# A change to a kernel

A Trainium2 kernel in raw Bass. Each change is traced through the code before it is run; then its result is given, and at the end why.

## The inputs

From the reference program:

~~~python
kernel_name = 'mk_decoder_preln_d2_seqx_r4_122df2'
~~~

The reference program's inputs, by name, type and shape:

~~~text
x: float32 [4, 512, 512]
fside_BxS2xS2_0: float32 [4, 512, 512]
ctx_1024: float32 [4, 512, 256]
fside_BxSx2_0: float32 [4, 512, 2]
L0_attn_conv_w: float32 [512, 1, 4]
L0_attn_conv_b: float32 [512]
L0_attn_xproj_w: float32 [160, 512]
L0_attn_dtproj_w: float32 [512, 128]
L0_attn_dtproj_b: float32 [512]
L0_attn_A_log: float32 [512, 16]
L0_attn_D_skip: float32 [512]
L0_ffn_W_router: float32 [512, 8]
L0_ffn_We_gate: float32 [8, 512, 352]
L0_ffn_We_up: float32 [8, 512, 352]
L0_ffn_We_down: float32 [8, 352, 512]
L0_ffn_Ws_gate: float32 [512, 704]
L0_ffn_Ws_up: float32 [512, 704]
L0_ffn_Ws_down: float32 [704, 512]
L1_attn_Wq: float32 [512, 2048]
L1_attn_Wk: float32 [512, 2048]
L1_attn_Wv: float32 [512, 2048]
L1_attn_conv_q_w: float32 [2048, 4]
L1_attn_conv_q_b: float32 [2048]
L1_attn_conv_k_w: float32 [2048, 4]
L1_attn_conv_k_b: float32 [2048]
L1_attn_conv_v_w: float32 [2048, 4]
L1_attn_conv_v_b: float32 [2048]
L1_attn_Wfa: float32 [512, 128]
L1_attn_Wfb: float32 [128, 2048]
L1_attn_A_log: float32 [16]
L1_attn_dt_bias: float32 [2048]
L1_attn_Wb: float32 [512, 16]
L1_attn_Wga: float32 [512, 128]
L1_attn_Wgb: float32 [128, 2048]
L1_attn_o_norm_w: float32 [128]
L1_attn_Wo: float32 [2048, 512]
L1_xattn_Wq: float32 [512, 512]
L1_xattn_Wkv: float32 [256, 1024]
L1_xattn_Wout: float32 [512, 512]
L1_xattn_bout: float32 [512]
L1_ffn_w1: float32 [1408, 512]
L1_ffn_w2: float32 [1408, 512]
L1_ffn_w3: float32 [512, 1408]
~~~

## The kernel

This version passes the check below. Parts that the changes do not touch are left out, as marked.

~~~python
from contextlib import ExitStack
import concourse.bass as bass
from concourse import mybir
F32 = mybir.dt.float32
BF16 = mybir.dt.bfloat16
U32 = mybir.dt.uint32
U16 = mybir.dt.uint16
ALU = mybir.AluOpType
ACT = mybir.ActivationFunctionType
AX = mybir.AxisListType.X
P = 128
B, S, D = 4, 512, 512
T = B * S
NT = T // P
DT = D // P
# ... lines 16 to 22 left out
    def sb(self, name, shape, dt=F32):
        return self.enter_context(self.nc.sbuf_tensor(f"{self.phase}_{name}", shape, dt))
    def ps(self, name, shape, dt=F32):
        return self.enter_context(self.nc.psum_tensor(f"{self.phase}_{name}", shape, dt))
    def sem(self, name):
        return self.nc.alloc_semaphore(f"{self.phase}_{name}")
# ... lines 29 to 136 left out
STATE, RANK, TAPS = 16, 128, 4
def selective_scan_layer(nc, g):
    with Scope(nc, "scan") as outer:
        hT = outer.sb("hT", [P, DT, T])
# ... lines 141 to 195 left out
            w_loaded = sc.sem("w_loaded")
# ... lines 197 to 283 left out
            steps = sc.sb("steps", [P, S])
# ... lines 285 to 355 left out
                        last = dve.tensor_scalar(d_diag[:, k, :], g["ident"][:], d_skip[:, k:k + 1], None, ALU.mult)
# ... lines 357 to 363 left out
                        def add(k):
                            xs = g["x"][:, bass.ds(b * TPB, TPB), k * P:(k + 1) * P]
                            dve.wait_ge(y_turned, b * DT + k + 1)
                            dve.tensor_tensor(xs, yT_ps[k % 2][:], xs, ALU.add).then_inc(y_added, 1)
# ... lines 368 to 387 left out
                        def turn(k):
                            i = b * DT + k
                            pe.wait_ge(y_copied, 2 + i + 1)
                            pe.wait_ge(y_added, i + 1)
                            for t in range(TPB):
                                last = pe.transpose(yT_ps[k % 2][:, t, :], y[:, k % 2, t * P:(t + 1) * P], g["ident"][:])
                            last.then_inc(y_turned, 1)
# ... lines 395 to 407 left out
def smooth_quant_layer(nc, g):
    with Scope(nc, "sq_h") as outer:
        hT = outer.sb("hT", [P, DT, T])
        layer_norm(nc, g, "sq", hT)
        KT = (DT, INNER // P)
# ... lines 413 to 424 left out
            qT = [sc.sb("xqT", [P, DT, S], BF16), sc.sb("wqT", [P, DT, S], BF16)]
# ... lines 426 to 428 left out
            silu = sc.sb("silu", [P, KT[1], S])
            up = sc.sb("up", [P, KT[1], S])
            actT = sc.sb("actT", [P, KT[1], S])
            back = sc.sb("back", [P, S])
# ... lines 433 to 435 left out
            w_loaded = sc.sem("w_loaded")
# ... lines 437 to 448 left out
            silu_done = sc.sem("silu_done")
# ... lines 450 to 597 left out
        hT = outer.sb("hT", [P, DT, T])
# ... lines 599 to 673 left out
            silu = sc.sb("silu", [P, 2, S])
# ... lines 675 to 680 left out
            silu_done = sc.sem("silu_done")
            act_done = sc.sem("act_done")
            out_done = sc.sem("out_done")
            out_added = sc.sem("out_added")
# ... lines 685 to 751 left out
                        def add(c):
                            for t in range(TPB):
                                i = c * TPB + t
                                dve.wait_ge(out_done, 2 * PER + (e * B + c) * TPB + t + 1)
                                dve.scalar_tensor_tensor(g["x"][:, i, :], out_ps[t][:], combine[:, i, bass.ds(e, 1)],
                                                         g["x"][:, i, :], ALU.mult, ALU.add).then_inc(out_added, 1)
# ... lines 758 to 763 left out
HEADS, K = 16, 128
L2_EPS, O_EPS = 1e-6, 1e-5
CHUNK = P
CHUNKS = S // CHUNK
HALVES = [1, 2, 4, 8, 16, 32, 64]
# ... lines 769 to 771 left out
        hT = outer.sb("hT", [P, DT, T])
        faT = outer.sb("faT", [P, T])
# ... lines 774 to 778 left out
def low_rank(nc, g, hT, faT, gaT, neg_a):
    with Scope(nc, "low") as sc:
# ... lines 781 to 783 left out
        beta = sc.sb("beta", [HEADS, T])
# ... lines 785 to 787 left out
        w_loaded = sc.sem("w_loaded")
# ... lines 789 to 794 left out
        with nc.Block() as block:
# ... lines 796 to 825 left out
            def _(dve):
                dve.wait_ge(a_exp, 1)
                dve.tensor_scalar(neg_a[:], neg_a[:], -1.0, None, ALU.mult)
                for c in range(B):
                    dve.wait_ge(f_done, c + 1)
                    dve.tensor_copy(faT[:, c * S:(c + 1) * S], f_ps[c % 2][:]).then_inc(copied, 1)
                    dve.tensor_copy(gaT[:, c * S:(c + 1) * S], g_ps[c % 2][:]).then_inc(copied, 1)
def delta_heads(nc, g, hT, faT, gaT, neg_a):
    NL = len(HALVES)
    PAD = TAPS - 1
    N = HEADS * B
    with Scope(nc, "delta_rule") as sc:
# ... lines 838 to 841 left out
        head_params = sc.sb("head_params", [P, 8])
        o_norm = sc.sb("o_norm", [P, 1])
        eps = sc.sb("eps", [P, 3])
        w_qkv = [sc.sb(f"w{i}", [P, DT, K]) for i in range(3)]
# ... lines 846 to 852 stand in the diff
        raw = [sc.sb(f"raw{i}", [P, PAD + S]) for i in range(3)]
        qkv = [[sc.sb(f"qkv{i}_{j}", [P, S]) for i in range(3)] for j in range(2)]
        q_n, k_n, vb = zip(*qkv)
        square = [raw[0][:, PAD:PAD + S], raw[1][:, PAD:PAD + S]]
        inv_norm = [sc.sb(f"inv_norm{i}", [P, S]) for i in range(2)]
        kb = sc.sb("kb", [P, S])
# ... lines 859 to 868 left out
        v_rows = [sc.sb(f"v_rows{j}", [P, CHUNKS, K]) for j in range(2)]
        gate = [sc.sb(f"gate{j}", [P, S]) for j in range(2)]
        QT = [sc.sb(f"QT{j}", [P, CHUNKS, CHUNK]) for j in range(2)]
        L_small = [sc.sb(f"L_small{j}", [P, CHUNKS, CHUNK]) for j in range(2)]
        L_large = [sc.sb(f"L_large{j}", [P, CHUNKS, CHUNK]) for j in range(2)]
        kb_state = [sc.sb(f"kb_state{j}", [P, S]) for j in range(2)]
        q_state = [sc.sb(f"q_state{j}", [P, S]) for j in range(2)]
        k_rows = [sc.sb(f"k_rows{j}", [P, CHUNKS, K]) for j in range(2)]
# ... lines 877 to 884 stand in the diff
        o_square = sc.sb("o_square", [P, S])
        o_inv = o_square
        o_gated = sc.sb("o_gated", [P, S])
        proj_ps = [sc.ps(f"proj{i}", [P, CHUNKS, CHUNK]) for i in range(2)]
        level_ps = [sc.ps(f"level{i}", [P, CHUNKS, CHUNK]) for i in range(2)]
# ... lines 890 to 892 left out
        out_ps = [seq_ps[:].rearrange("p a b -> p (a b)"), o_ps[:]]
# ... lines 894 to 896 left out
        eps_made = sc.sem("eps_made")
        w_loaded = sc.sem("w_loaded")
        wg_loaded = sc.sem("wg_loaded")
        wo_loaded = sc.sem("wo_loaded")
        beta_loaded = sc.sem("beta_loaded")
# ... lines 902 to 908 stand in the diff
        u1_done = sc.sem("u1_done")
# ... lines 910 to 913 left out
        vb_done = sc.sem("vb_done")
        q_normed = sc.sem("q_normed")
        k_normed = sc.sem("k_normed")
# ... lines 917 to 921 left out
        level_read = sc.sem("level_read")
# ... lines 923 to 931 left out
        to_state = sc.sem("to_state")
# ... lines 933 to 936 left out
        o_ready = sc.sem("o_ready")
# ... lines 938 to 954 stand in the diff
                 (13, "WT", "W", None, COPY_A, 4, 5),
                 (15, "R", "WT", "L_large", COPY_A, 5, 5),
                 (15, "RT", "L_large", "WT", COPY_V, 5, 5),
                 (17, "W", "RT", "W", SUB, 6, 6),
# ... lines 959 to 968 left out
        def flat(ap):
            return ap[:].rearrange("p a b -> p (a b)")
# ... lines 971 to 974 left out
        def pipeline(engine, *stages):
            def step(h, b, of):
                for s in range(SLOTS):
                    for d in reversed(of):
                        stages[d](s, h + (b - d) // B, (b - d) % B)
            depth = len(stages)
            for b in range(B):
                step(0, b, [d for d in range(depth) if d <= b])
            with engine.Fori(1, HEADS) as h:
                for b in range(B):
                    step(h, b, range(depth))
            for b in range(depth - 1):
                step(HEADS, b, range(b + 1, depth))
# ... lines 988 to 994 stand in the diff
                for i, name in enumerate("qkv"):
                    w, bias = ((g["conv_q_w"], g["conv_q_b"]), (g["conv_k_w"], g["conv_k_b"]), (g["conv_v_w"], g["conv_v_b"]))[i]
                    sp.dma_start(conv_w[i][:], w.rearrange("(h p) j -> p h j", p=P)).then_inc(params_loaded, 16)
                    sp.dma_start(conv_b[i][:], bias).then_inc(params_loaded, 16)
                sp.dma_start(dt_bias[:], g["dt_bias"]).then_inc(params_loaded, 16)
# ... lines 1000 to 1014 stand in the diff
                            sp.dma_start(w_gb[:], g["kda_wgb"][:, bass.ds(h * K, K)]).then_inc(wg_loaded, 16)
                        elif b == 2:
                            if later:
                                sp.wait_ge(out_done, TPB * B * h)
                            sp.dma_start(w_o[:], g["kda_wo"][bass.ds(h * K, K), :]).then_inc(wo_loaded, 16)
                load_head(0, False)
                with sp.Fori(1, HEADS) as h:
                    load_head(h, True)
                sp.wait_ge(params_loaded, 16 * 8)
                sp.wait_ge(w_loaded, 64 * HEADS)
                sp.wait_ge(wg_loaded, 16 * HEADS)
                sp.wait_ge(wo_loaded, 16 * HEADS)
                sp.wait_ge(beta_loaded, 16 * N)
            @block.gpsimd
            def _(pool):
                pool.memset(level_mask[:], 1.0)
                for j in range(2):
                    for buf in (QT[j], L_small[j], L_large[j]):
# ... lines 1033 to 1037 left out
                for i, s in enumerate(HALVES):
# ... lines 1039 to 1042 left out
                    pool.affine_select(out=m, in_=m, compare_op=ALU.is_ge, fill=0.0, base=s - 1,
                                       pattern=[[0, CHUNKS], [2 * s, CHUNK // (2 * s)], [0, s]], channel_multiplier=-1)
                pool.drain()
# ... lines 1046 to 1057 stand in the diff
                        i = (slot - LEVEL_SLOT) // 2
                        s = HALVES[i]
                        first = halves(suffix[:], s, 0)
                        if i > 0:
                            pool.wait_ge(suffix_done, NL * n + i)
                            if i == 1:
                                pool.wait_ge(k_normed, n + 1)
                            pool.wait_ge(level_done, (NL + 1) * n + i)
                            pool.tensor_tensor(halves(k_first[:, i % 2, :], s, 0), halves(k_n[p][:], s, 0), first,
                                               ALU.mult).then_inc(k_ready, 1)
                            pool.wait_ge(k_ready, (NL - 1) * n + i)
                            pool.wait_ge(prefix_done, NL * n + i)
# ... lines 1070 to 1073 left out
                        pool.tensor_tensor(first, first, whole_second, ALU.mult).then_inc(suffix_done, 1)
                    elif slot == STATE_SLOT:
                        pool.wait_ge(suffix_done, NL * (n + 1))
                        pool.wait_ge(proj_read, PROJ * n)
                        pool.tensor_tensor(k_state[:], k_n[p][:], suffix[:], ALU.mult).then_inc(k_state_done, 1)
                        pool.wait_ge(prefix_done, NL * (n + 1))
                        pool.tensor_tensor(kb_state[p][:], kb[:], prefix[:], ALU.mult)
# ... lines 1081 to 1089 stand in the diff
                act.wait_ge(masks_made, 1)
                act.wait_ge(eps_made, 1)
                act.wait_ge(act_params_made, 1)
                def front(slot, h, b):
                    n, p = h * B + b, b % 2
                    if slot == 0 and b == 0:
                        act.drain()
                        act.activation(head_params[:], act_params[:, h, :], ACT.Copy)
                        act.drain()
                    if slot == 0:
                        act.wait_ge(proj_done, PROJ * n + DECAY + 1)
# ... lines 1101 to 1121 stand in the diff
                        act.activation(inv_norm[0][:], flat(bank(Q_NORM, p)), ACT.Ln, bias=eps[:, 0:1],
# ... lines 1123 to 1137 stand in the diff
                            act.wait_ge(o_ready, n - 1)
                        act.activation(gate[p][:], flat(bank(GATE, p)), ACT.Sigmoid).then_inc(proj_read, 1)
                def middle(slot, h, b):
                    n, p = h * B + b, b % 2
# ... lines 1142 to 1147 stand in the diff
                            act.activation(inv[name][:], inv_ps[i % 2][:], ACT.Copy).then_inc(inv_copied, 1)
                def back(slot, h, b):
                    n = h * B + b
                    if slot < 3 * CHUNKS and slot % 3 == 1:
                        c = slot // 3
                        act.wait_ge(vd_done, CHUNKS * n + c + 1)
                        act.wait_ge(to_state, CHUNKS * n + c)
                        act.activation(vd[:], seq_ps[:, 1, :], ACT.Copy).then_inc(vd_copied, 1)
                    elif slot == SQUARE_SLOT:
# ... lines 1157 to 1166 stand in the diff
            @block.vector
            def _(dve):
# ... lines 1169 to 1178 left out
                def front(slot, h, b):
                    n, p = h * B + b, b % 2
                    def take(i):
# ... lines 1182 to 1187 left out
                        last.then_inc(level_read, 1)
# ... lines 1189 to 1194 left out
                    if slot == 0:
                        dve.wait_ge(proj_read, PROJ * n + DECAY + 1)
                        dve.scalar_tensor_tensor(az[:], z[:], -1.0, z[:], ALU.mult, ALU.max).then_inc(abs_done, 1)
                        dve.wait_ge(exp_done, n + 1)
# ... lines 1199 to 1227 stand in the diff
                        dve.wait_ge(q_normed, n + 1)
                        second_halves(0)
                    elif LEVEL_SLOT <= slot < LEVEL_SLOT + 2 * NL and (slot - LEVEL_SLOT) % 2 == 0:
                        i = (slot - LEVEL_SLOT) // 2
                        whole_first = halves(prefix[:], HALVES[i], 0)[:, :, HALVES[i] - 1:HALVES[i]].to_broadcast([P, S // (2 * HALVES[i]), HALVES[i]])
                        dve.wait_ge(suffix_done, NL * n + i + 1)
                        dve.wait_ge(level_done, (NL + 1) * n + i + 1)
                        if i == 0 and not first_steps(n):
                            dve.wait_ge(to_state, CHUNKS * (n - 1))
# ... lines 1237 to 1240 left out
                        if i == 0:
                            dve.copy_predicated(QT[p][:], diag_bits, level_ps[0][:]).then_inc(level_read, 1)
# ... lines 1243 to 1249 left out
                def middle(slot, h, b):
                    n, p = h * B + b, b % 2
                    for i, (at, name, left, right, by, _, _) in enumerate(steps):
                        if at == slot and by != COPY_A:
                            dve.wait_ge(inv_done, NS * n + i + 1)
                            if by == COPY_V:
                                dve.tensor_copy(inv[name][:], inv_ps[i % 2][:]).then_inc(inv_added, 1)
                            else:
                                dve.tensor_tensor(X[p][:], X[p][:], inv_ps[i % 2][:],
                                                  ALU.add if by == ADD else ALU.subtract).then_inc(inv_added, 1)
                def back(slot, h, b):
# ... lines 1261 to 1281 left out
                    elif slot > OUT_SLOT and (slot - OUT_SLOT) % 2 == 1 and slot < OUT_SLOT + 2 * TPB:
                        t = (slot - OUT_SLOT) // 2
                        xr = g["x"][:, b * TPB + t, :]
                        dve.wait_ge(out_done, TPB * n + t + 1)
                        dve.tensor_tensor(xr, xr, out_ps[t % 2], ALU.add).then_inc(out_added, 1)
                pipeline(dve, front, middle, back)
            @block.tensor
            def _(pe):
                pe.wait_ge(masks_made, 1)
                def free_bank(i, n, p):
                    before = PROJ * n + i - 1
                    if not (first_steps(n) and before <= 0):
                        pe.wait_ge(proj_read, before)
                    return bank(i, p)
# ... lines 1296 to 1312 stand in the diff
                    elif slot == GATE_SLOT:
# ... lines 1314 to 1324 stand in the diff
                        for c in range(CHUNKS):
                            at = slice(c * CHUNK, (c + 1) * CHUNK)
                            last = pe.matmul(level_ps[0][:, c, :], k_n[p][:, at], q_n[p][:, at], start=True, stop=True)
                        last.then_inc(level_done, 1)
                    if LEVEL_SLOT <= slot < LEVEL_SLOT + 2 * NL and (slot - LEVEL_SLOT) % 2 == 0:
                        i = (slot - LEVEL_SLOT) // 2
# ... lines 1331 to 1336 stand in the diff
                            last = pe.matmul(level_ps[(i + 1) % 2][:, c, :], left,
                                             qb_second[:, i % 2, c, :, :].rearrange("p j m -> p (j m)"), start=True, stop=True)
                        last.then_inc(level_done, 1)
                def middle(slot, h, b):
                    n, p = h * B + b, b % 2
                    if slot == 0:
                        pe.wait_ge(k_state_done, n + 1)
                        to = free_bank(K_ROWS, n, p)
# ... lines 1345 to 1350 stand in the diff
                                pe.wait_ge(state_ops_done, n + 1)
                                pe.wait_ge(level_read, (NL + 1) * (n + 1))
# ... lines 1353 to 1361 left out
                def back(slot, h, b):
# ... lines 1363 to 1396 left out
X_HEADS, X_DIM, CTX_DIM = 32, 16, 256
# ... lines 1398 to 1400 left out
PART_PAIRS = [(a, b) for a in range(PARTS) for b in range(PARTS) if a + b < 2 * PARTS - 2]
# ... lines 1402 to 1411 left out
            hT = inner.sb("hT", [P, DT, T])
# ... lines 1413 to 1460 left out
        wq = sc.sb("wq", [P, DT, D])
# ... lines 1462 to 1472 left out
        w_loaded = sc.sem("w_loaded")
# ... lines 1474 to 1476 left out
        v_copied = sc.sem("v_copied")
# ... lines 1478 to 1609 left out
    N = B * DT
# ... lines 1611 to 1622 left out
        out_ps = sc.ps("out_ps", [P, S])
# ... lines 1624 to 1640 left out
        def steps(engine, step):
            for j in range(H):
                step(0, j, j == 0, False)
            with engine.Fori(1, N - 1) as n:
                for j in range(H):
                    step(n, j, False, False)
            for j in range(H):
                step(N - 1, j, False, j == H - 1)
# ... lines 1649 to 1693 left out
                def turn(n, j, i):
                    m = n * H + j
                    pe.wait_ge(exp_done, TPB + TPB * (m + 1))
                    pe.wait_ge((even_copied, odd_copied)[i % 2], 2 * m + i // 2)
                    for q in range(TPB):
                        last = pe.transpose(turned[i % 2][:, q, :], probs[:, j % 2, q, i * P:(i + 1) * P], g["ident"][:])
                    last.then_inc(probs_turned, 1)
# ... lines 1701 to 1711 left out
                def step(n, j, first, last):
                    before = (n, j - 1) if j else (n - 1, H - 1)
                    if first:
                        score(n, j)
                    if not last:
                        score(*((n, j + 1) if j + 1 < H else (n + 1, 0)))
                    for i in range(TPB):
                        turn(n, j, i)
                        if i % 2 == 1 and not first:
                            weigh(*before, i - 1)
                            weigh(*before, i)
                    if last:
                        for i in range(TPB):
                            weigh(n, j, i)
# ... lines 1726 to 1735 left out
                def step(n, j, first, last):
                    m = n * H + j
                    if first:
                        for i in range(TPB):
                            maximum(n, j, i)
                    for i in range(TPB):
                        if not last:
                            maximum(*((n, j + 1) if j + 1 < H else (n + 1, 0)), i)
                        if i % 2 == 1:
                            dve.wait_ge(probs_turned, TPB * m + i + 1)
                            dve.tensor_copy(probsT[:, j % 2, i, :], turned[1][:].rearrange("p a b -> p (a b)")).then_inc(odd_copied, 1)
                    dve.tensor_copy(sums_flat[:, n, j, :], head_sums[:, j % 2, :]).then_inc(sums_copied, 1)
                    if j == 0 and not first:
                        copy_out(n - 1)
                    if last:
                        copy_out(n)
# ... lines 1752 to 1760 left out
                def step(n, j, first, last):
                    m = n * H + j
                    if first:
                        for i in range(TPB):
                            exponent(n, j, i)
                    for i in range(TPB):
                        if i % 2 == 0:
                            act.wait_ge(probs_turned, TPB * m + i + 1)
                            act.activation(probsT[:, j % 2, i, :], turned[0][:].rearrange("p a b -> p (a b)"),
                                           ACT.Copy).then_inc(even_copied, 1)
                        if not last:
                            exponent(*((n, j + 1) if j + 1 < H else (n + 1, 0)), i)
# ... lines 1773 to 1779 left out
        out_ps = [sc.ps(f"out{j}", [P, D]) for j in range(2)]
        w_loaded = sc.sem("w_loaded")
# ... lines 1782 to 1785 left out
        out_done = sc.sem("out_done")
        out_added = sc.sem("out_added")
# ... lines 1788 to 1845 left out
FFN = 1408
FT = FFN // P
FFN_CHUNKS = [(lo, min(S, FFN - lo)) for lo in range(0, FFN, S)]
FC = len(FFN_CHUNKS)
QFLOOR = 1e-5
def bitlinear_layer(nc, g):
    with Scope(nc, "ffn") as outer:
        h = outer.sb("h", [P, NT, D])
        wq = [outer.sb("w1q", [P, DT, FFN], BF16), outer.sb("w2q", [P, DT, FFN], BF16), outer.sb("w3q", [P, FT, D], BF16)]
        w_mean = outer.sb("w_mean", [P, 3])
        normalize_rows(nc, g, "ffn", h)
        with Scope(nc, "ternary") as sc:
# ... lines 1858 to 1860 left out
            inv = sc.sb("inv", [P, 3])
            total = [sc.ps(f"total{i}", [P, 1]) for i in range(3)]
            w_loaded = [sc.sem(f"w_loaded{i}") for i in range(3)]
# ... lines 1864 to 1899 left out
                        pe.matmul(total[i][:], g["ones"][:], part[:, i:i + 1], start=True, stop=True).then_inc(total_done, 1)
# ... lines 1901 to 1910 stand in the diff
            aq = sc.sb("aq", [P, FFN], BF16)
            aqT = sc.sb("aqT", [P, FT, P], BF16)
            xq_ps = sc.ps("xq_ps", [P, DT, P], BF16)
            gate_ps = [sc.ps(f"gate_ps{j}", [P, S]) for j in range(2)]
            up_ps = [sc.ps(f"up_ps{j}", [P, S]) for j in range(2)]
            aq_ps = sc.ps("aq_ps", [P, 2 * DT * 2, P], BF16)
            out_ps = sc.ps("out_ps", [P, D])
            xq_done = sc.sem("xq_done")
            xq_turned = sc.sem("xq_turned")
            xq_copied = sc.sem("xq_copied")
            hidden_done = sc.sem("hidden_done")
            silu_done = sc.sem("silu_done")
            act_done = sc.sem("act_done")
            aq_done = sc.sem("aq_done")
            aq_turned = sc.sem("aq_turned")
# ... lines 1926 to 2003 stand in the diff
    g = {name.removeprefix("in_"): nc.dram_tensor(name, a.shape, mybir.dt.from_np(a.dtype), kind="ExternalInput").ap()
# ... lines 2005 to 2008 left out
    g["beta_dram"] = nc.dram_tensor("beta_dram", (HEADS, T), F32).ap()
# ... lines 2010 to 2012 left out
        g["ident"] = sc.sb("ident", [P, P])
# ... lines 2014 to 2081 left out
~~~

## The check

Each version is built for the chip and then run in the instruction-level simulator with its race detector on. The run must end, and the outputs must be finite and agree with the reference within bounds. A version can fail by a data race, a semaphore race, a deadlock, NaN or inf, wrong values, a read of memory that it has not written, or a refusal by the build. The simulator fills memory that was never written with NaN and refuses most reads of bytes that still belong to an earlier tile.

## Change 1, to the kernel above

~~~diff
--- before.py
+++ after.py
@@ -846,7 +846,7 @@
         w_fb = sc.sb("w_fb", [P, K])
         w_gb = sc.sb("w_gb", [P, K])
         w_o = sc.sb("w_o", [P, D])
-        beta = sc.sb("beta", [P, S])
+        beta = [sc.sb(f"beta{j}", [P, S]) for j in range(2)]
         level_mask = sc.sb("level_mask", [P, NL, S // 2], BF16)
         diag_mask = g["ident"][:].unsqueeze(1).to_broadcast([P, CHUNKS, P])
         diag_bits = g["ident"][:].bitcast(U32).unsqueeze(1).to_broadcast([P, CHUNKS, P])
@@ -877,8 +877,8 @@
         decay_end = [sc.sb(f"decay_end{j}", [P, CHUNKS]) for j in range(2)]
         X = [sc.sb(f"X{j}", [P, CHUNKS, CHUNK]) for j in range(2)]
         inv = {name: sc.sb(name, [P, CHUNKS, CHUNK]) for name in
-               ("LT", "L2", "L2T", "L4", "L4T", "L8T", "WT", "R", "RT", "R2", "R2T")}
-        inv["R4T"] = inv["LT"]
+               ("LT", "L2", "L2T", "L4", "L4T", "L8T", "WT")}
+        inv.update(R=inv["L2"], RT=inv["L2T"], R2=inv["L4"], R2T=inv["L4T"], R4T=inv["LT"])
         state = sc.sb("state", [P, 2, K])
         rhs = sc.sb("rhs", [P, K])
         vd = sc.sb("vd", [P, K])
@@ -902,7 +902,11 @@
         proj_done = sc.sem("proj_done")
         proj_read = sc.sem("proj_read")
         conv_done = sc.sem("conv_done")
+        conv_v_done = sc.sem("conv_v_done")
         silu_done = sc.sem("silu_done")
+        silu_v_done = sc.sem("silu_v_done")
+        v_turned = sc.sem("v_turned")
+        v_copied = sc.sem("v_copied")
         squared = sc.sem("squared")
         abs_done = sc.sem("abs_done")
         exp_done = sc.sem("exp_done")
@@ -938,17 +942,17 @@
         out_done = sc.sem("out_done")
         out_added = sc.sem("out_added")
         SLOTS = 27
-        NORMS, SCALE, QB_SLOT, LEVEL_SLOT, GATE_SLOT, STATE_SLOT = 7, 8, 11, 12, 18, 26
-        SQUARE_SLOT, NORM_SLOT, LN_SLOT, EXP_SLOT, GATED_SLOT, OUT_SLOT = 12, 13, 14, 16, 17, 18
-        DECAY, V, Q, KEY, Q_NORM, K_NORM, V_ROWS, GATE, K_ROWS, PROJ = range(10)
-        ORDER = (2, 0, 1)
+        QB_SLOT, LEVEL_SLOT, GATE_SLOT, STATE_SLOT = 11, 12, 19, 26
+        V_SLOT = 9
+        SQUARE_SLOT, NORM_SLOT, INV_SLOT, GATED_SLOT, OUT_SLOT = 12, 13, 14, 16, 18
+        DECAY, Q, KEY, V, Q_NORM, K_NORM, GATE, K_ROWS, PROJ = range(9)
         COPY_A, COPY_V, ADD, SUB = "scalar copies", "vector copies", "vector adds", "vector subtracts"
-        steps = [(1, "LT", "L_small", None, COPY_A, 0, 0),
-                 (3, "L2", "LT", "L_small", COPY_A, 1, 0),
-                 (3, "L2T", "L_small", "LT", COPY_V, 1, 0),
-                 (6, "W", "L2T", "W", ADD, 2, 1),
-                 (6, "L4", "L2T", "L2", COPY_A, 2, 1),
-                 (6, "L4T", "L2", "L2T", COPY_V, 2, 2),
+        steps = [(2, "LT", "L_small", None, COPY_A, 0, 0),
+                 (4, "L2", "LT", "L_small", COPY_A, 1, 0),
+                 (4, "L2T", "L_small", "LT", COPY_V, 1, 0),
+                 (7, "W", "L2T", "W", ADD, 2, 1),
+                 (7, "L4", "L2T", "L2", COPY_A, 2, 1),
+                 (7, "L4T", "L2", "L2T", COPY_V, 2, 2),
                  (8, "W", "L4T", "W", ADD, 3, 3),
                  (8, "L8T", "L4", "L4T", COPY_A, 3, 3),
                  (10, "W", "L8T", "W", ADD, 4, 4),
@@ -988,7 +992,7 @@
         def first_steps(n):
             return isinstance(n, int) and n < 2
         def bank(i, p):
-            return proj_ps[(i + p) % 2]
+            return proj_ps[(i + p * PROJ) % 2]
         with nc.Block() as block:
             @block.sync
             def _(sp):
@@ -1000,15 +1004,15 @@
                 sp.dma_start(o_norm[:], g["o_norm_w"]).then_inc(params_loaded, 16)
                 def load_head(h, later):
                     if later:
-                        sp.wait_ge(proj_done, PROJ * (B * h - 1) + KEY + 1)
+                        sp.wait_ge(proj_done, PROJ * (B * h - 1) + V + 1)
                     for w, to in ((g["kda_wq"], w_qkv[0]), (g["kda_wk"], w_qkv[1]), (g["kda_wv"], w_qkv[2])):
                         sp.dma_start(to[:], w.rearrange("(k p) n -> p k n", p=P)[:, :, bass.ds(h * K, K)]).then_inc(w_loaded, 16)
                     sp.dma_start(w_fb[:], g["kda_wfb"][:, bass.ds(h * K, K)]).then_inc(w_loaded, 16)
                     for b in range(B):
-                        if later or b > 0:
-                            sp.wait_ge(vb_done, h * B + b)
-                            sp.wait_ge(k_normed, h * B + b)
-                        sp.dma_start(beta[:], g["beta_dram"][bass.ds(h, 1), b * S:(b + 1) * S].to_broadcast([P, S])).then_inc(beta_loaded, 16)
+                        if later or b > 1:
+                            sp.wait_ge(vb_done, h * B + b - 1)
+                            sp.wait_ge(k_normed, h * B + b - 1)
+                        sp.dma_start(beta[b % 2][:], g["beta_dram"][bass.ds(h, 1), b * S:(b + 1) * S].to_broadcast([P, S])).then_inc(beta_loaded, 16)
                         if b == 0:
                             if later:
                                 sp.wait_ge(proj_done, PROJ * (B * h - 1) + GATE + 1)
@@ -1046,12 +1050,10 @@
                 pool.nop().then_inc(masks_made, 1)
                 def front(slot, h, b):
                     n, p = h * B + b, b % 2
-                    if slot == 3:
-                        pool.wait_ge(silu_done, 3 * n + 1)
-                        pool.wait_ge(beta_loaded, 16 * (n + 1))
-                        pool.tensor_tensor(vb[p][:], vb[p][:], beta[:], ALU.mult).then_inc(vb_done, 1)
+                    if slot == 4:
+                        pool.wait_ge(silu_done, 2 * n + 2)
                         pool.memset(suffix[:], 1.0)
-                    elif slot == SCALE:
+                    elif slot == 7:
                         pool.wait_ge(inv_norm_done, 2 * n + 2)
                         pool.tensor_tensor(q_n[p][:], q_n[p][:], inv_norm[0][:], ALU.mult).then_inc(q_normed, 1)
                     elif LEVEL_SLOT <= slot < LEVEL_SLOT + 2 * NL and (slot - LEVEL_SLOT) % 2 == 0:
@@ -1081,9 +1083,15 @@
                         pool.tensor_tensor(q_state[p][:], q_n[p][:], prefix[:], ALU.mult)
                         pool.wait_ge(level_read, (NL + 1) * n + HALVES.index(SMALL))
                         pool.tensor_tensor(X[p][:], diag_mask, L_small[p][:], ALU.subtract).then_inc(state_ops_done, 1)
-                def nothing(slot, h, b):
+                def middle(slot, h, b):
+                    n, p = h * B + b, b % 2
+                    if slot == 4:
+                        pool.wait_ge(silu_v_done, n + 1)
+                        pool.wait_ge(beta_loaded, 16 * (n + 1))
+                        pool.tensor_tensor(vb[p][:], vb[p][:], beta[p][:], ALU.mult).then_inc(vb_done, 1)
+                def back(slot, h, b):
                     pass
-                pipeline(pool, front, nothing, nothing)
+                pipeline(pool, front, middle, back)
             @block.scalar
             def _(act):
                 act.wait_ge(params_loaded, 16 * 8)
@@ -1101,21 +1109,19 @@
                         act.activation(z[:], flat(bank(DECAY, p)), ACT.Identity, bias=head_params[:, 6:7]).then_inc(proj_read, 1)
                         act.wait_ge(abs_done, n + 1)
                         act.activation(e[:], az[:], ACT.Exp, scale=-1.0).then_inc(exp_done, 1)
-                    if slot in (1, 3, 5):
-                        i, use = ORDER[slot // 2], V + slot // 2
-                        act.wait_ge(proj_done, PROJ * n + use + 1)
-                        act.activation(raw[i][:, PAD:PAD + S], flat(bank(use, p)), ACT.Copy)
-                        act.activation(qkv[p][i][:], flat(bank(use, p)), ACT.Identity, bias=head_params[:, i:i + 1],
+                    if slot in (0, 1, 4):
+                        i = min(slot, 2)
+                        act.wait_ge(proj_done, PROJ * n + Q + i + 1)
+                        act.activation(raw[i][:, PAD:PAD + S], flat(bank(Q + i, p)), ACT.Copy)
+                        act.activation(qkv[p][i][:], flat(bank(Q + i, p)), ACT.Identity, bias=head_params[:, i:i + 1],
                                        scale=head_params[:, 3 + i:4 + i]).then_inc(proj_read, 1)
-                    if slot in (2, 4, 6):
-                        turn = slot // 2
-                        i = ORDER[turn - 1]
-                        act.wait_ge(conv_done, 3 * n + turn)
+                    if slot in (1, 3):
+                        i = slot // 2
+                        act.wait_ge(conv_done, 2 * n + i + 1)
                         act.activation(qkv[p][i][:], qkv[p][i][:], ACT.Silu).then_inc(silu_done, 1)
-                        if turn > 1:
-                            act.wait_ge(silu_done, 3 * n + turn)
-                            act.activation(square[i], qkv[p][i][:], ACT.Square).then_inc(squared, 1)
-                    elif slot == NORMS:
+                        act.wait_ge(silu_done, 2 * n + i + 1)
+                        act.activation(square[i], qkv[p][i][:], ACT.Square).then_inc(squared, 1)
+                    elif slot == 5:
                         act.wait_ge(u1_done, n + 1)
                         act.activation(lnu[:], u1[:], ACT.Ln).then_inc(ln_done, 1)
                         act.wait_ge(proj_done, PROJ * n + Q_NORM + 1)
@@ -1123,15 +1129,13 @@
                                        scale=float(K)).then_inc(proj_read, 1)
                         act.wait_ge(proj_done, PROJ * n + K_NORM + 1)
                         act.activation(inv_norm[1][:], flat(bank(K_NORM, p)), ACT.Ln, bias=eps[:, 1:2]).then_inc(proj_read, 1)
-                    elif slot == SCALE:
+                    elif slot == 6:
                         act.wait_ge(proj_read, PROJ * n + K_NORM + 1)
                         for i in (1, 0):
                             act.activation(inv_norm[i][:], inv_norm[i][:], ACT.Exp, scale=-0.5).then_inc(inv_norm_done, 1)
+                    elif slot == 7:
                         act.wait_ge(softplus_done, n + 1)
                         act.activation(prefix[:], lnu[:], ACT.Exp, scale=head_params[:, 7:8]).then_inc(decay_done, 1)
-                    elif slot == LEVEL_SLOT:
-                        act.wait_ge(proj_done, PROJ * n + V_ROWS + 1)
-                        act.activation(v_rows[p][:], bank(V_ROWS, p)[:], ACT.Copy).then_inc(proj_read, 1)
                     elif slot == GATE_SLOT:
                         act.wait_ge(proj_done, PROJ * n + GATE + 1)
                         if not first_steps(n):
@@ -1142,6 +1146,14 @@
                     if slot == 0:
                         act.wait_ge(proj_done, PROJ * n + K_ROWS + 1)
                         act.activation(k_rows[p][:], bank(K_ROWS, p)[:], ACT.Copy).then_inc(proj_read, 1)
+                    elif slot == 2:
+                        act.wait_ge(conv_v_done, n + 1)
+                        act.activation(vb[p][:], vb[p][:], ACT.Silu).then_inc(silu_v_done, 1)
+                    elif slot == V_SLOT:
+                        if not first_steps(n):
+                            act.wait_ge(to_state, CHUNKS * (n - 1))
+                        act.wait_ge(v_turned, n + 1)
+                        act.activation(v_rows[p][:], level_ps[1][:], ACT.Copy).then_inc(v_copied, 1)
                     for i, (at, name, left, right, by, _, _) in enumerate(steps):
                         if at == slot and by == COPY_A:
                             act.wait_ge(inv_done, NS * n + i + 1)
@@ -1157,10 +1169,9 @@
                         act.wait_ge(to_state, CHUNKS * (n + 1))
                         act.wait_ge(o_ready, n)
                         act.activation(o_square[:], o_ps[:], ACT.Square).then_inc(o_squared, 1)
-                    elif slot == LN_SLOT:
+                    elif slot == INV_SLOT:
                         act.wait_ge(o_norm_done, n + 1)
                         act.activation(o_inv[:], flat(seq_ps), ACT.Ln, bias=eps[:, 2:3], scale=1.0 / K)
-                    elif slot == EXP_SLOT:
                         act.drain()
                         act.activation(o_inv[:], o_inv[:], ACT.Exp, scale=-0.5).then_inc(o_inv_done, 1)
                 pipeline(act, front, middle, back)
@@ -1199,29 +1210,29 @@
                         dve.tensor_scalar(u1[:], e[:], 1.0, None, ALU.add).then_inc(u1_done, 1)
                         dve.drain()
                         dve.scalar_tensor_tensor(e[:], u1[:], 1.0, e[:], ALU.subtract, ALU.subtract)
-                    elif slot in (1, 3, 5):
-                        i = ORDER[slot // 2]
-                        dve.wait_ge(proj_read, PROJ * n + V + slot // 2 + 1)
+                    elif slot in (1, 2, 5):
+                        i = min(slot - 1, 2)
+                        dve.wait_ge(proj_read, PROJ * n + Q + i + 1)
                         for back_by in range(1, TAPS):
                             last = dve.scalar_tensor_tensor(qkv[p][i][:], raw[i][:, PAD - back_by:PAD - back_by + S],
                                                             conv_w[i][:, h, PAD - back_by:PAD - back_by + 1], qkv[p][i][:],
                                                             ALU.mult, ALU.add)
                             if back_by < TAPS - 1:
                                 dve.drain()
-                        last.then_inc(conv_done, 1)
-                    elif slot == NORMS:
+                        last.then_inc(conv_v_done if i == 2 else conv_done, 1)
+                    elif slot == 6:
                         dve.wait_ge(ln_done, n + 1)
                         dve.scalar_tensor_tensor(lnu[:], u1[:], 1.0, lnu[:], ALU.is_gt, ALU.mult)
                         dve.drain()
                         dve.tensor_tensor(lnu[:], lnu[:], e[:], ALU.subtract)
                         dve.drain()
                         dve.scalar_tensor_tensor(lnu[:], z[:], 0.0, lnu[:], ALU.max, ALU.add).then_inc(softplus_done, 1)
-                    elif slot == SCALE:
+                    elif slot == 7:
                         dve.wait_ge(inv_norm_done, 2 * n + 1)
                         dve.tensor_tensor(k_n[p][:], k_n[p][:], inv_norm[1][:], ALU.mult)
                         dve.drain()
                         dve.wait_ge(beta_loaded, 16 * (n + 1))
-                        dve.tensor_tensor(kb[:], k_n[p][:], beta[:], ALU.mult).then_inc(k_normed, 1)
+                        dve.tensor_tensor(kb[:], k_n[p][:], beta[p][:], ALU.mult).then_inc(k_normed, 1)
                     elif slot == QB_SLOT:
                         dve.drain()
                         dve.wait_ge(decay_done, n + 1)
@@ -1296,17 +1307,16 @@
                 def front(slot, h, b):
                     n, p = h * B + b, b % 2
                     tokens = slice(b * S, (b + 1) * S)
-                    if slot == 0:
-                        pe.wait_ge(w_loaded, 64 * (h + 1))
-                        pe.matmul(flat(free_bank(DECAY, n, p)), w_fb[:], faT[:, tokens], start=True, stop=True).then_inc(proj_done, 1)
-                    if slot < 6:
-                        turn, half = divmod(slot, 2)
-                        to = flat(free_bank(V + turn, n, p) if half == 0 else bank(V + turn, p))
-                        for k in range(half * DT // 2, (half + 1) * DT // 2):
-                            last = pe.matmul(to, w_qkv[ORDER[turn]][:, k, :], hT[:, k, tokens], start=(k == 0), stop=(k == DT - 1))
-                        if half == 1:
-                            last.then_inc(proj_done, 1)
-                    elif slot == NORMS:
+                    if slot in (0, 1, 2):
+                        if slot == 0:
+                            pe.wait_ge(w_loaded, 64 * (h + 1))
+                            pe.matmul(flat(free_bank(DECAY, n, p)), w_fb[:], faT[:, tokens], start=True, stop=True).then_inc(proj_done, 1)
+                        i = slot
+                        to = flat(free_bank(Q + i, n, p))
+                        for k in range(DT):
+                            last = pe.matmul(to, w_qkv[i][:, k, :], hT[:, k, tokens], start=(k == 0), stop=(k == DT - 1))
+                        last.then_inc(proj_done, 1)
+                    elif slot == 4:
                         for i in range(2):
                             pe.wait_ge(squared, 2 * n + i + 1)
                             pe.matmul(flat(free_bank(Q_NORM + i, n, p)), g["ones"][:], square[i], start=True, stop=True).then_inc(proj_done, 1)
@@ -1314,11 +1324,6 @@
                         pe.wait_ge(wg_loaded, 16 * (h + 1))
                         pe.matmul(flat(free_bank(GATE, n, p)), w_gb[:], gaT[:, tokens], start=True, stop=True).then_inc(proj_done, 1)
                     if slot == LEVEL_SLOT:
-                        pe.wait_ge(vb_done, n + 1)
-                        to = free_bank(V_ROWS, n, p)
-                        for c in range(CHUNKS):
-                            last = pe.transpose(to[:, c, :], vb[p][:, c * CHUNK:(c + 1) * CHUNK], g["ident"][:])
-                        last.then_inc(proj_done, 1)
                         pe.wait_ge(q_normed, n + 1)
                         pe.wait_ge(k_normed, n + 1)
                         pe.wait_ge(level_read, (NL + 1) * n)
@@ -1331,6 +1336,8 @@
                         pe.wait_ge(qb_ready, NL * n + i + 1)
                         pe.wait_ge(k_ready, (NL - 1) * n + i)
                         pe.wait_ge(level_read, (NL + 1) * n + i)
+                        if i == 0:
+                            pe.wait_ge(v_copied, n)
                         for c in range(CHUNKS):
                             at = slice(c * CHUNK, (c + 1) * CHUNK)
                             left = k_n[p][:, at] if i == 0 else k_first[:, i % 2, at]
@@ -1345,6 +1352,12 @@
                         for c in range(CHUNKS):
                             last = pe.transpose(to[:, c, :], k_state[:, c * CHUNK:(c + 1) * CHUNK], g["ident"][:])
                         last.then_inc(proj_done, 1)
+                    elif slot == V_SLOT:
+                        pe.wait_ge(vb_done, n + 1)
+                        pe.wait_ge(level_read, (NL + 1) * (n + 1))
+                        for c in range(CHUNKS):
+                            last = pe.transpose(level_ps[1][:, c, :], vb[p][:, c * CHUNK:(c + 1) * CHUNK], g["ident"][:])
+                        last.then_inc(v_turned, 1)
                     for i, (at, name, left, right, by, copied, added) in enumerate(steps):
                         if at == slot:
                             if i == 0:
@@ -1901,10 +1914,10 @@
         with Scope(nc, "ternary_ffn") as sc:
             x_max = sc.sb("x_max", [P, 2])
             x_inv = sc.sb("x_inv", [P, 2])
-            scales = sc.sb("scales", [P, 3])
+            scales = sc.sb("scales", [P, 2, 3])
             rounded = sc.sb("rounded", [P, D])
             xq = sc.sb("xq", [P, D], BF16)
-            xqT = sc.sb("xqT", [P, DT, P], BF16)
+            xqT = sc.sb("xqT", [P, 2, DT, P], BF16)
             silu = sc.sb("silu", [P, 2, S])
             act_rows = sc.sb("act_rows", [P, FFN])
             act_rounded = sc.sb("act_rounded", [P, FFN])
@@ -1926,78 +1939,124 @@
             aq_copied = sc.sem("aq_copied")
             out_done = sc.sem("out_done")
             out_added = sc.sem("out_added")
+            def steps(engine, step):
+                step(0, 0, True, False)
+                with engine.Fori(0, (NT - 2) // 2) as pair:
+                    for j in range(2):
+                        step(2 * pair + 1 + j, (1 + j) % 2, False, False)
+                step(NT - 1, (NT - 1) % 2, False, True)
+            def buffer(p, c):
+                return (p * FC + c) % 2
             with nc.Block() as block:
                 @block.sync
                 def _(sp):
                     sp.sem_inc(act_done, 2)
+                    sp.sem_inc(out_added, 1)
                 @block.vector
                 def _(dve):
-                    with dve.Fori(0, NT) as t:
+                    def quantize(t, p):
                         dve.tensor_reduce(x_max[:, 0:1], h[:, t, :], AX, ALU.max, apply_absolute_value=True)
                         dve.drain()
                         dve.tensor_scalar(x_max[:, 0:1], x_max[:, 0:1], QFLOOR, 1.0 / QMAX, ALU.max, ALU.mult)
                         dve.drain()
                         dve.reciprocal(x_inv[:, 0:1], x_max[:, 0:1])
-                        dve.tensor_scalar(scales[:, 0:2], w_mean[:, 0:2], x_max[:, 0:1], None, ALU.mult)
+                        dve.tensor_scalar(scales[:, p, 0:2], w_mean[:, 0:2], x_max[:, 0:1], None, ALU.mult)
                         dve.drain()
                         dve.tensor_scalar(rounded[:], h[:, t, :], x_inv[:, 0:1], ROUND, ALU.mult, ALU.add)
                         dve.drain()
+                        dve.wait_ge(xq_turned, t)
                         dve.tensor_scalar(xq[:], rounded[:], ROUND, None, ALU.subtract).then_inc(xq_done, 1)
+                    def activate(t, p):
                         for c, (lo, n) in enumerate(FFN_CHUNKS):
+                            j = buffer(p, c)
                             dve.wait_ge(silu_done, t * FC + c + 1)
-                            dve.scalar_tensor_tensor(act_rows[:, lo:lo + n], up_ps[c % 2][:, 0:n], scales[:, 1:2],
-                                                     silu[:, c % 2, 0:n], ALU.mult, ALU.mult).then_inc(act_done, 1)
-                            dve.drain()
+                            dve.scalar_tensor_tensor(act_rows[:, lo:lo + n], up_ps[j][:, 0:n], scales[:, p, 1:2],
+                                                     silu[:, j, 0:n], ALU.mult, ALU.mult).then_inc(act_done, 1)
+                        dve.drain()
                         dve.tensor_reduce(x_max[:, 1:2], act_rows[:], AX, ALU.max, apply_absolute_value=True)
                         dve.drain()
                         dve.tensor_scalar(x_max[:, 1:2], x_max[:, 1:2], QFLOOR, 1.0 / QMAX, ALU.max, ALU.mult)
                         dve.drain()
                         dve.reciprocal(x_inv[:, 1:2], x_max[:, 1:2])
-                        dve.tensor_scalar(scales[:, 2:3], w_mean[:, 2:3], x_max[:, 1:2], None, ALU.mult)
+                        dve.tensor_scalar(scales[:, p, 2:3], w_mean[:, 2:3], x_max[:, 1:2], None, ALU.mult)
                         dve.drain()
                         dve.tensor_scalar(act_rounded[:], act_rows[:], x_inv[:, 1:2], ROUND, ALU.mult, ALU.add)
                         dve.drain()
+                        dve.wait_ge(aq_turned, t)
                         dve.tensor_scalar(aq[:], act_rounded[:], ROUND, None, ALU.subtract).then_inc(aq_done, 1)
+                    def add(t, p):
                         dve.wait_ge(out_done, t + 1)
-                        dve.scalar_tensor_tensor(g["x"][:, t, :], out_ps[:], scales[:, 2:3], g["x"][:, t, :],
+                        dve.scalar_tensor_tensor(g["x"][:, t, :], out_ps[:], scales[:, p, 2:3], g["x"][:, t, :],
                                                  ALU.mult, ALU.add).then_inc(out_added, 1)
                         dve.drain()
+                    def step(t, p, first, last):
+                        if first:
+                            quantize(t, p)
+                        if not last:
+                            quantize(t + 1, 1 - p)
+                        activate(t, p)
+                        if not first:
+                            add(t - 1, 1 - p)
+                        if last:
+                            add(t, p)
+                    steps(dve, step)
                 @block.tensor
                 def _(pe):
-                    with pe.Fori(0, NT) as t:
+                    def turn(t):
                         pe.wait_ge(xq_done, t + 1)
+                        pe.wait_ge(xq_copied, t)
                         for k in range(DT):
                             last = pe.transpose(xq_ps[:, k, :], xq[:, k * P:(k + 1) * P], g["ident16"][:])
                         last.then_inc(xq_turned, 1)
+                    def out(t):
+                        pe.wait_ge(aq_copied, t + 1)
+                        pe.wait_ge(out_added, t + 1)
+                        for k in range(FT):
+                            last = pe.matmul(out_ps[:], aqT[:, k, :], wq[2][:, k, :], start=(k == 0), stop=(k == FT - 1))
+                        last.then_inc(out_done, 1)
+                    def step(t, p, first, last_step):
+                        if first:
+                            turn(t)
                         pe.wait_ge(xq_copied, t + 1)
                         for c, (lo, n) in enumerate(FFN_CHUNKS):
                             pe.wait_ge(act_done, t * FC + c + 1)
                             for i, to in ((0, gate_ps), (1, up_ps)):
                                 for k in range(DT):
-                                    last = pe.matmul(to[(c) % 2][:, 0:n], xqT[:, k, :], wq[i][:, k, lo:lo + n],
+                                    last = pe.matmul(to[buffer(p, c)][:, 0:n], xqT[:, p, k, :], wq[i][:, k, lo:lo + n],
                                                      start=(k == 0), stop=(k == DT - 1))
                             last.then_inc(hidden_done, 1)
+                        if not last_step:
+                            turn(t + 1)
+                        if not first:
+                            out(t - 1)
                         pe.wait_ge(aq_done, t + 1)
+                        pe.wait_ge(aq_copied, t)
                         for k in range(FT):
                             last = pe.transpose(aq_ps[:, k, :], aq[:, k * P:(k + 1) * P], g["ident16"][:])
                         last.then_inc(aq_turned, 1)
-                        pe.wait_ge(aq_copied, t + 1)
-                        pe.wait_ge(out_added, t)
-                        for k in range(FT):
-                            last = pe.matmul(out_ps[:], aqT[:, k, :], wq[2][:, k, :], start=(k == 0), stop=(k == FT - 1))
-                        last.then_inc(out_done, 1)
+                        if last_step:
+                            out(t)
+                    steps(pe, step)
                 @block.scalar
                 def _(act):
-                    with act.Fori(0, NT) as t:
+                    def copy(t, p):
                         act.wait_ge(xq_turned, t + 1)
-                        act.activation(xqT[:], xq_ps[:], ACT.Copy).then_inc(xq_copied, 1)
+                        act.activation(xqT[:, p, :, :], xq_ps[:], ACT.Copy).then_inc(xq_copied, 1)
+                    def step(t, p, first, last):
+                        if first:
+                            copy(t, p)
                         for c, (lo, n) in enumerate(FFN_CHUNKS):
+                            j = buffer(p, c)
                             act.wait_ge(hidden_done, t * FC + c + 1)
                             act.wait_ge(act_done, t * FC + c + 1)
-                            act.activation(silu[:, c % 2, 0:n], gate_ps[c % 2][:, 0:n], ACT.Silu,
-                                           scale=scales[:, 0:1]).then_inc(silu_done, 1)
+                            act.activation(silu[:, j, 0:n], gate_ps[j][:, 0:n], ACT.Silu,
+                                           scale=scales[:, p, 0:1]).then_inc(silu_done, 1)
+                        if not last:
+                            copy(t + 1, 1 - p)
                         act.wait_ge(aq_turned, t + 1)
+                        act.wait_ge(out_done, t)
                         act.activation(aqT[:], aq_ps[:, 0:FT, :], ACT.Copy).then_inc(aq_copied, 1)
+                    steps(act, step)
 PHASES = [selective_scan_layer, smooth_quant_layer, expert_layer, delta_rule_layer, cross_attention_layer,
           bitlinear_layer]
 def program(nc, arrays, phases):
~~~

### Trace

1. The diff, in order.
   - `beta` becomes two buffers.
   - `R`, `RT`, `R2` and `R2T` become aliases of `L2`, `L2T`, `L4` and `L4T`.
   - Four semaphores are new: `conv_v_done`, `silu_v_done`, `v_turned`, `v_copied`.
   - The slot constants, the projection order and the first `steps` slots change. `PROJ` is now 8, and `bank` uses `p * PROJ`.
   - SP: the weight wait names `V`, and beta loads wait one step less.
   - Pool: vb times beta moves to middle slot 4; the suffix memset is at slot 4.
   - ACT, DVE, PE: Q, KEY, V slots are renumbered, and V's silu and transpose move to the middle stage on `level_ps[1]`.
   - Bitlinear: `scales` and `xqT` are doubled, and the loop becomes a software pipeline with one extra `out_added` increment.

2. Projection banks. Use g = 8n + i goes to bank i % 2, since 8p is even. PE writes DECAY and Q at slot 0, KEY at 1, V at 2, the norms at 4, GATE at 19, and K_ROWS at middle slot 0 of the next step, which runs ahead of front because of `reversed(of)`. ACT reads in the same order at slots 0, 0, 1, 4, 5, 5, 19 and next 0. `free_bank` waits for 8n + i - 1 reads. For V at n=1 that is 10, so DECAY and Q of n=1 are read, Q being the previous user of V's bank. The banks hold.

3. Convolution counts. DVE slots 1, 2, 5 give i = 0, 1, 2. The first two raise `conv_done` to 2n+1 and 2n+2; the third raises `conv_v_done`. ACT slots 1 and 3 wait for `2 * n + i + 1`. Is `raw[2]` overwritten while DVE still reads it? ACT's middle slot 2 waits `conv_v_done` for n-1 in step n, ahead of front slot 4, which rewrites `raw[2]`. `raw[0]` and `raw[1]` double as squares; ACT has waited for both norm matmuls of n-1. Closed.

4. The earlier slots. `prefix` is now written at ACT slot 7. Pool reads it for n-1 in `q_state`, before `state_ops_done`; ACT's middle slot 2 waits for `inv_done` of LT, whose PE matmul waits `state_ops_done`. Slot 2 precedes 7. `kb` at DVE slot 7 is likewise behind L2T at middle slot 4. `z`, `e` and `u1` are behind `softplus_done` and `ln_done`.

5. V rows. PE at middle slot 9 waits `vb_done` n+1 and `level_read` 8(n+1), so every level of n has been read before `level_ps[1]` is overwritten. Front's first write to that bank, at slot 12 with i=0, waits `v_copied`. ACT's `v_rows[p]` write waits `to_state` CHUNKS*(n-1), covering the reader of n-2. Does the last n escape the `v_copied` wait, with no later front? ACT makes later inverse copies in order that PE waits on before back. The Trainium skill's PSUM page states strict FIFO for ScalarE, and no later line breaks that chain.

6. Inverse aliases. `L2` and `L2T` are last read by the slot 7 products; `L4` and `L4T` by those of slot 8. `R` and `RT` are written at 15. The products that use R2 lie in left-out lines, but their writes follow R. No overlap is shown.

7. Beta. The old wait was `vb_done` and `k_normed` at n before load n, so beta n-1 had been consumed, and consumers had waited for its load. Only one load could be in flight. Now `if later or b > 1:` waits for n-1 counts, which prove only that n-2 was consumed.
   - h=0: beta 0 is issued with no wait; `w_gb` follows; beta 1 is issued with no wait. Both add 16 to `beta_loaded`.
   - Loop trip, n=6: SP waits `vb_done` 5 and `k_normed` 5, so betas 0 to 4 have been consumed. Nothing says beta 5 has landed, and load 6 may be in flight with it.
   - n=63: the waits are 62, and loads 62 and 63 may overlap in the same way.

8. Does each wait still name one load? DVE slot 7 waits `dve.wait_ge(beta_loaded, 16 * (n + 1))`. At n=0 that is 16. With beta 0 and beta 1 in flight, engine increments from both can make up 16, say 12 from beta 0 and 4 from beta 1. Being on one SP queue is not an order: the Trainium skill's "DMA: Bandwidth & Descriptors" says completion is not FIFO per issuing engine, and that two in-flight DMAs sharing a semaphore can pass the earlier threshold too soon; it asks for one semaphore per in-flight slot. Double buffering protects the destination bytes from overwrite, but not the meaning of the count. Could another wait close it? `kb` reads `beta[0]` directly after this wait, and `w_loaded` covers other transfers. It stays open.

9. The other DMA counts. `w_loaded` at 64(h+1) counts all four loads of a head, and the next head's loads wait for V of the last step. `wg_loaded` and `wo_loaded` have one load outstanding per head, behind GATE and `out_done`. Those are unambiguous, unlike beta.

10. Bitlinear. FC is 3; chunk m = 3t+c uses buffer m % 2, which `buffer(p, c)` matches. `steps` runs t=0, then 1 to 14 in seven pairs, then 15 with p=1. `act_done` starts at 2, so wait m+1 proves chunk m-2 consumed. `out_added` starts at 1: `out(0)` needs 1, and DVE cannot add before `out_done` is 1; `out(15)` needs 16 = 1 + 15. `xq_ps`, `aq_ps`, `xq`, `aq` and `aqT` each have a return wait (`xq_copied`, `aq_copied`, `xq_turned`, `aq_turned`, `out_done`).

11. Could this pipeline deadlock? At t=1, DVE quantizes 2 after `xq_turned` 2, given by PE in step 0; PE turns 2, then runs `out(0)` with `aq_copied` 1 from ACT step 0; DVE gives `aq_done` 2 before waiting `out_done` 1. At t=15, `out(14)` precedes ACT's wait for `out_done` 15. No cycle. `scales[:, p, 2:3]` survives until `add`, since quantize writes only 0:2. Closed.

12. SBUF falls in the delta phase: four 2 KiB buffers go and one comes. Bitlinear grows by about 1 KiB.

13. Weighing: the pipelines, banks and counts close. What remains is `beta_loaded`, where two unordered transfers feed a wait that must identify the first, from n=0 on. The expected failure is a semaphore race on that wait. The doubt is whether the detector treats transfers of one queue as ordered.

Verdict before the run: it fails with a semaphore race (chance of passing: 30 in 100).

### Result

The version failed with a semaphore race.

~~~text
SemaphoreRace: DVE (I-6597) waits for semaphore $122 delta_rule_beta_loaded >= 16, which can be met by SP (I-4896) (incremented it to 16) and also by SP (I-4898) (incremented it to 32): on hardware the wait may pass after either.
~~~

## Trying a fix

Step 8 of the trace found this fault: DVE (I-6597) waits for `beta_loaded` >= 16, with SP's I-4896 and I-4898 as the loads of beta 0 and 1. A repair can count each buffer's loads on its own semaphore, which keeps the double buffering.

~~~diff
--- before.py
+++ after.py
@@ -899,5 +899,5 @@
         wg_loaded = sc.sem("wg_loaded")
         wo_loaded = sc.sem("wo_loaded")
-        beta_loaded = sc.sem("beta_loaded")
+        beta_loaded = [sc.sem(f"beta_loaded{j}") for j in range(2)]
         proj_done = sc.sem("proj_done")
         proj_read = sc.sem("proj_read")
@@ -1013,5 +1013,5 @@
                             sp.wait_ge(vb_done, h * B + b - 1)
                             sp.wait_ge(k_normed, h * B + b - 1)
-                        sp.dma_start(beta[b % 2][:], g["beta_dram"][bass.ds(h, 1), b * S:(b + 1) * S].to_broadcast([P, S])).then_inc(beta_loaded, 16)
+                        sp.dma_start(beta[b % 2][:], g["beta_dram"][bass.ds(h, 1), b * S:(b + 1) * S].to_broadcast([P, S])).then_inc(beta_loaded[b % 2], 16)
                         if b == 0:
                             if later:
@@ -1029,5 +1029,6 @@
                 sp.wait_ge(wg_loaded, 16 * HEADS)
                 sp.wait_ge(wo_loaded, 16 * HEADS)
-                sp.wait_ge(beta_loaded, 16 * N)
+                for j in range(2):
+                    sp.wait_ge(beta_loaded[j], 16 * (N // 2))
             @block.gpsimd
             def _(pool):
@@ -1088,5 +1089,5 @@
                     if slot == 4:
                         pool.wait_ge(silu_v_done, n + 1)
-                        pool.wait_ge(beta_loaded, 16 * (n + 1))
+                        pool.wait_ge(beta_loaded[p], 16 * (h * (B // 2) + b // 2 + 1))
                         pool.tensor_tensor(vb[p][:], vb[p][:], beta[p][:], ALU.mult).then_inc(vb_done, 1)
                 def back(slot, h, b):
@@ -1232,5 +1233,5 @@
                         dve.tensor_tensor(k_n[p][:], k_n[p][:], inv_norm[1][:], ALU.mult)
                         dve.drain()
-                        dve.wait_ge(beta_loaded, 16 * (n + 1))
+                        dve.wait_ge(beta_loaded[p], 16 * (h * (B // 2) + b // 2 + 1))
                         dve.tensor_tensor(kb[:], k_n[p][:], beta[p][:], ALU.mult).then_inc(k_normed, 1)
                     elif slot == QB_SLOT:
~~~

B is 4, so each parity has two loads per head and load n is number `h * (B // 2) + b // 2 + 1` on its semaphore. Load n waits for `vb_done` and `k_normed` at n - 1, so both readers of load n - 2 have passed their waits before it is issued. The totals are 32 loads each, 16 * 32 in the last waits. One more semaphore is used. The larger risk is a second fault in the reordered projections or the bitlinear pipeline. Chance of passing: 80 in 100.

The patched version passed the check.

The run confirms that the patched version passes the check with one `beta_loaded` semaphore per buffer; it was not run on a chip. The patch cures the fault: each count now has one load in flight, and no wait on `vb_done` or `k_normed` was added. It gives up no overlap and no part of the change, only one more semaphore. The five hunks were run together, so none is proven alone.

## Why change 1 failed

The rule that decides is in the Trainium skill's "DMA: Bandwidth & Descriptors": two DMAs in flight on one semaphore can fill an earlier threshold before the earlier DMA has landed; the page asks for one semaphore per in-flight slot.

Before the change, load n waited until load n-1 had landed and been consumed, which kept a single load in flight.

A chip could be harmed: the page reports stale partitions from such a shared semaphore in one trn2 test program. This kernel was not run on a chip.

The trace in hindsight. The forecast of the trace was right. Step 8 decided it, and step 7 supplied the arithmetic: counts of n-1 prove only that n-2 was consumed, which recounts correctly at n=6 and n=63. Both steps hold.

The result settles the doubt of step 13: the check does not treat the `beta_loaded` increments of these two transfers on one SP queue as ordered. Step 6 rested partly on left-out lines for the products that use `R2`, and step 5 on ScalarE's queue being FIFO. The message speaks to neither; the patched version passed with both left as they were.

To carry over. When a single DMA destination becomes a double buffer and its issue waits are loosened by one step, check how many loads can be in flight per completion semaphore; a wait that must show that the older load alone has landed needs a semaphore that no newer load increments, unless the newer load is issued only after that wait has passed or after the older load has landed.
